# A change to a kernel

A Trainium2 kernel in raw Bass. Each change is traced through the code before it is run; then its result is given, and at the end why.

## The inputs

The reference program's inputs, by name, type and shape:

~~~text
L0_attn_hidden_states: float32 [8, 512, 128]
L0_attn_Wq: float32 [128, 256]
L0_attn_Wk: float32 [128, 256]
L0_attn_Wv: float32 [128, 128]
L0_attn_Wo: float32 [128, 128]
L0_ffn_Wg: float32 [128, 512]
L0_ffn_bg: float32 [512]
L0_ffn_Wu: float32 [128, 512]
L0_ffn_bu: float32 [512]
L0_ffn_Wd: float32 [512, 128]
L0_ffn_bd: float32 [128]
L0_ffn_Wq: float32 [128, 512]
L0_ffn_keys: float32 [4, 64, 2, 64]
L0_ffn_down_embed: float32 [512, 128]
L0_ffn_up_embed: float32 [512, 128]
L1_attn_norm1_w: float32 [128]
L1_attn_norm2_w: float32 [128]
L1_attn_in_proj_w: float32 [128, 512]
L1_attn_in_proj_b: float32 [512]
L1_attn_conv_w: float32 [256, 1, 3]
L1_attn_conv_b: float32 [256]
L1_attn_dt_w: float32 [256, 64]
L1_attn_dt_b: float32 [64]
L1_attn_bp_w: float32 [256, 64]
L1_attn_bp_b: float32 [64]
L1_attn_cp_w: float32 [256, 64]
L1_attn_cp_b: float32 [64]
L1_attn_s2i_w: float32 [64, 256]
L1_attn_s2i_b: float32 [256]
L1_attn_D_param: float32 [256]
L1_attn_out_w: float32 [256, 128]
L1_attn_out_b: float32 [128]
L1_attn_gate_w: float32 [128, 4]
L1_attn_gate_b: float32 [4]
L1_attn_e_w1: float32 [4, 128, 512]
L1_attn_e_b1: float32 [4, 512]
L1_attn_e_w2: float32 [4, 512, 128]
L1_attn_e_b2: float32 [4, 128]
L1_ffn_Wqkv: float32 [6, 128, 3072]
L1_ffn_q_scale: float32 [6, 64]
L1_ffn_k_scale: float32 [6, 64]
L1_ffn_Wo: float32 [6, 1024, 128]
L1_ffn_ln_g: float32 [6, 128]
L1_ffn_ln_b: float32 [6, 128]
L1_ffn_W1: float32 [6, 128, 682]
L1_ffn_b1: float32 [6, 682]
L1_ffn_W2: float32 [6, 341, 128]
L1_ffn_b2: float32 [6, 128]
~~~

## The kernel

This version passes the check below. Parts that the changes do not touch are left out, as marked.

~~~python
from contextlib import ExitStack
import numpy as np
import concourse.bass as bass
from concourse import mybir
from concourse.alu_op_type import AluOpType as ALU
ACT = mybir.ActivationFunctionType
F32 = mybir.dt.float32
BF16 = mybir.dt.bfloat16
AX = mybir.AxisListType
P = 128
SEQS, SEQ = 8, 512
TILE = 128
TILES = SEQ // TILE
DEPTH = 6
HEADS, DH = 16, 64
HALF = DH // 2
LOOK = 32
BAND = LOOK + TILE
FF = 341
FCH = [(0, 128), (128, 128), (256, FF - 256)]
QK_SCALE = 8.0
NORM_MIN = 1e-12
LN_SHIFT = 20
W_QK = 0
W_V = W_QK + 2 * HEADS * DH
W_O = W_V + HEADS * DH
W_1 = W_O + HEADS * DH
W_2 = W_1 + 2 * FF
W_P = W_2 + 3 * P
PAR = {"qA": 0, "qB": 1, "kA": 2, "kB": 3, "g": 4, "b": 5, "b1": 6, "b2": 12}
W_END = W_P + 13
class Signal:
    def __init__(self, sem, per=0):
        self.sem, self.per, self.n = sem, per, 0
    def up(self, ins):
        ins.then_inc(self.sem, 1)
        self.n += 1
    def wait(self, eng, n, turn=0):
        eng.wait_ge(self.sem, turn * self.per + n if self.per else n)
    def wait_own(self, eng, turn=0):
        self.wait(eng, self.n, turn)
    def full(self):
        assert self.n == self.per, (self.n, self.per)
def network(nc, xf, w_dram, tab_dram, const, depth, seqs):
    with ExitStack() as ctx:
        def sb(name, shape, dt=F32):
            return ctx.enter_context(nc.sbuf_tensor("c_" + name, shape, dt))
        def ps(name, shape, dt=F32):
            return ctx.enter_context(nc.psum_tensor("c_" + name, shape, dt))
        def sig(name, per=0):
            return Signal(ctx.enter_context(nc.semaphore("c_" + name)), per)
        ident, ones_mean, ones_head, col = const.ident, const.mean, const.head, const.col
        W = sb("W", [P, W_END])
        base = sb("base", [P, 4, SEQ])
        TC = sb("TC", [P, 2, 2, SEQ])
        TS = sb("TS", [P, 2, 2, SEQ])
        xs = sb("xs", [P, SEQ])
        ab = sb("ab", [P, 2, 2, SEQ])
        sq = sb("sq", [P, 2, SEQ])
        lnr = sb("lnr", [P, SEQ])
# ... lines 61 to 64 left out
        QK = sb("QK", [P, 2, 4, 2, SEQ])
        V = sb("V", [P, TILES, HEADS * DH])
        OT = sb("OT", [P, HEADS // 2, SEQ])
        mx = sb("mx", [P, 2, 4])
        nb = sb("nb", [P, 2, 4])
        sums = sb("sums", [P, 2, 4])
# ... lines 71 to 82 left out
        S = ps("S", [P, 4, 512])
        PAB = ps("PAB", [P, 2, 512])
        PT = ps("PT", [P, 512])
        PX = ps("PX", [P, 512])
        def wqk(kind, g, half):
            c = W_QK + ((kind * 4 + g) * 2 + half) * P
            return W[:, c:c + P]
        def par(name, k=0):
            return W[:, W_P + PAR[name] + k:W_P + PAR[name] + k + 1]
        NS = 16
        weights_in = sig("weights_in")
        base_in = sig("base_in")
        layer_done = sig("layer_done", 1)
        tables = sig("tables", 8)
        zeroed = sig("zeroed")
        shifted = sig("shifted", 2)
        projected = sig("projected", 8)
        copied = sig("copied", 8)
        summed = sig("summed", 8)
        logs = sig("logs", 8)
        rinvs = sig("rinvs", 8)
        prods = sig("prods", 16)
# ... lines 105 to 138 left out
        with nc.Block() as block:
            @block.sync
            def _(sp):
                sp.dma_start(base[:, :, :], tab_dram).then_inc(base_in.sem, 16)
                with sp.Fori(0, depth) as l:
                    layer_done.wait(sp, 0, l * seqs)
                    sp.dma_start(W[:, :], w_dram[bass.ds(l, 1), :, :].rearrange("a p c -> (a p) c")).then_inc(weights_in.sem, 16)
            @block.gpsimd
            def _(pool):
                zeroed.up(nc.gpsimd.memset(Pb[:, :, :, 0:128], 0.0))
                zeroed.up(nc.gpsimd.memset(x1[:, 0:1], 0.0))
                def rotate(u, turn):
                    prods.wait(pool, 2 * u + 2, turn)
                    if u >= 2:
                        qk_ready.wait(pool, u - 1, turn)
                    r = rot[:, u % 2]
                    rotated.up(nc.gpsimd.tensor_tensor(r[:, 0, :], tc_[:, 0, :], ts_[:, 1, :], ALU.subtract))
                    rotated.up(nc.gpsimd.tensor_tensor(r[:, 1, :], tc_[:, 1, :], ts_[:, 0, :], ALU.add))
                def normalise(n, turn):
                    rs_ready.wait(pool, n + 1, turn)
                    lo = 96 if n % 4 else 128
                    p = Pb[:, n % 2, :, lo:]
                    r = rs[:, n % 2, :].unsqueeze(2).broadcast_to([P, 4, 96 + BAND - lo])
                    p_ready.up(nc.gpsimd.tensor_tensor(p, p, r, ALU.mult))
                with pool.Fori(0, depth) as l:
                    with pool.Fori(0, seqs) as s:
                        turn = l * seqs + s
                        for q in (rotated, p_ready):
                            q.n = 0
                        rotate(0, turn)
                        rotate(1, turn)
                        for n in range(NS):
                            normalise(n, turn)
                            if n // 4 < 3 and n % 4 == 1:
                                rotate(2 * (n // 4) + 2, turn)
                            if n // 4 < 3 and n % 4 == 3:
                                rotate(2 * (n // 4) + 3, turn)
                        rotated.full()
                        p_ready.full()
            @block.scalar
            def _(act):
                nc.scalar.preload_act_table_set("natural_log_exp_and_others")
                def halves(u, turn):
                    projected.wait(act, u + 1, turn)
                    if u >= 2:
                        prods.wait(act, 2 * u - 2, turn)
                    if u >= 1:
                        summed.wait(act, u, turn)
                    nc.scalar.activation(ab[:, u % 2], PAB[:, :, :], ACT.Copy)
                    copied.up(nc.scalar.activation(sq[:, :, :], PAB[:, :, :], ACT.Square))
                def inverse_norm(u, turn):
                    summed.wait(act, u + 1, turn)
                    if u >= 2:
                        qk_ready.wait(act, u - 1, turn)
                    if u >= 1:
                        rinvs.wait(act, u, turn)
                    logs.up(nc.scalar.activation(lnr[:, :], PAB[:, 0, :], ACT.Ln, bias=col["tiny"], scale=float(2 ** LN_SHIFT)))
                    logs.wait(act, u + 1, turn)
                    rinvs.up(nc.scalar.activation(rinv[:, u % 2], lnr[:, :], ACT.Exp, bias=col["shift"], scale=-0.5))
                def v_copy(i, turn):
                    v_done.wait(act, i + 1, turn)
                    src = (PT, PX)[i % 2]
                    v_copied.up(nc.scalar.activation(V[:, i // 2, (i % 2) * 512:(i % 2) * 512 + 512], src[:, :], ACT.Copy))
                def exp(n, turn):
                    nb_ready.wait(act, n + 1, turn)
                    if n >= 2:
                        pt_done.wait(act, n - 1, turn)
                        rs_ready.wait(act, n - 1, turn)
                    lo = 0 if n % 4 else LOOK
                    for j in range(4):
                        e = nc.scalar.activation(Pb[:, n % 2, j, 96 + lo:], S[:, j, lo:BAND], ACT.Exp,
                                                 bias=nb[:, n % 2, j:j + 1], scale=QK_SCALE, accum_out=sums[:, n % 2, j:j + 1])
                    exps.up(e)
                def prev_copy(n, turn):
                    if n % 4:
                        pt_done.wait(act, n + 1, turn)
                        if n >= 2:
                            pv_done.wait(act, n - 1, turn)
                        px_copied.up(nc.scalar.activation(PT2s[:, n % 2], PX[:, 256:384].rearrange("p (j q) -> p j q", j=4), ACT.Copy))
                def out_copy(n, turn):
                    g, t = n // 4, n % 4
                    pv_done.wait(act, n + 1, turn)
                    po_copied.up(nc.scalar.activation(OT[:, 2 * g:2 * g + 2, t * TILE:(t + 1) * TILE],
                                                      PX[:, 0:256].rearrange("p (j q) -> p j q", j=2), ACT.Copy))
                zeroed.wait(act, 2)
                with act.Fori(0, depth) as l:
                    with act.Fori(0, seqs) as s:
                        turn = l * seqs + s
                        act.wait_ge(weights_in.sem, l * 16 + 16)
                        mine = (copied, logs, rinvs, v_copied, exps, px_copied, po_copied, squared, lnv, rstd_ready, gelus)
                        for q in mine:
# ... lines 230 to 266 left out
            def _(pe):
                def proj(u, turn):
                    kind, g = unit[u]
                    if u == 0:
                        shifted.wait(pe, 2, turn)
                    else:
                        copied.wait(pe, u, turn)
                        logs.wait(pe, u, turn)
                    nc.tensor.matmul(PAB[:, 0, :], wqk(kind, g, 0), xs[:, :], start=True, stop=True)
                    projected.up(nc.tensor.matmul(PAB[:, 1, :], wqk(kind, g, 1), xs[:, :], start=True, stop=True))
                def sumsq(u, turn):
                    copied.wait(pe, u + 1, turn)
                    nc.tensor.matmul(PAB[:, 0, :], ones_head, sq[:, 0, :], start=True, stop=False)
                    summed.up(nc.tensor.matmul(PAB[:, 0, :], ones_head, sq[:, 1, :], start=False, stop=True))
                def v_proj(i, turn):
                    if i >= 2:
                        v_copied.wait(pe, i - 1, turn)
                    t, h = i // 2, i % 2
                    v_done.up(nc.tensor.matmul((PT, PX)[h][:, :], xs[:, t * TILE:(t + 1) * TILE],
                                               W[:, W_V + h * 512:W_V + h * 512 + 512], start=True, stop=True))
                def scores(n, turn):
# ... lines 288 to 290 left out
                    if n >= 1:
                        exps.wait(pe, n, turn)
                    lo = 0 if t else LOOK
                    k0 = t * TILE - LOOK + lo
                    for j in range(4):
# ... lines 296 to 302 left out
                def turn_probs(n, turn):
                    p_ready.wait(pe, n + 1, turn)
                    if n >= 1:
                        pt_copied.wait(pe, n, turn)
                        po_copied.wait(pe, n, turn)
                    else:
                        v_copied.wait(pe, 8, turn)
                    for j in range(4):
# ... lines 311 to 331 left out
                with pe.Fori(0, depth) as l:
                    with pe.Fori(0, seqs) as s:
                        turn = l * seqs + s
                        pe.wait_ge(weights_in.sem, l * 16 + 16)
                        mine = (projected, summed, v_done, s_done, pt_done, pv_done, wo_done, mean_done, var_done, hg_done, w2_done)
                        for q in mine:
# ... lines 338 to 383 left out
            def _(dve):
                def products(u, turn):
                    kind = unit[u][0]
                    copied.wait(dve, u + 1, turn)
                    if u >= 1:
                        rotated.wait(dve, 2 * u, turn)
                    prods.up(nc.vector.tensor_tensor(tc_[:, :, :], ab[:, u % 2], TC[:, kind], ALU.mult))
                    prods.up(nc.vector.tensor_tensor(ts_[:, :, :], ab[:, u % 2], TS[:, kind], ALU.mult))
                def finish(u, turn):
                    kind, g = unit[u]
                    rotated.wait(dve, 2 * u + 2, turn)
                    rinvs.wait(dve, u + 1, turn)
                    r = rinv[:, u % 2].unsqueeze(1).broadcast_to([P, 2, SEQ])
                    qk_ready.up(nc.vector.scalar_tensor_tensor(out=QK[:, kind, g], in0=r, scalar=1.0 / NORM_MIN,
                                                               in1=rot[:, u % 2], op0=ALU.min, op1=ALU.mult))
                def row_max(n, turn):
                    s_done.wait(dve, n + 1, turn)
                    lo = 0 if n % 4 else LOOK
                    maxed.up(nc.vector.tensor_reduce(mx[:, n % 2], S[:, :, lo:BAND], AX.X, ALU.max))
                    maxed.wait(dve, n + 1, turn)
                    if n >= 2:
                        exps.wait(dve, n - 1, turn)
                    nb_ready.up(nc.vector.tensor_scalar(nb[:, n % 2], mx[:, n % 2], -QK_SCALE, None, ALU.mult))
                def inv_sum(n, turn):
                    exps.wait(dve, n + 1, turn)
                    if n >= 2:
                        p_ready.wait(dve, n - 1, turn)
                    rs_ready.up(nc.vector.reciprocal(rs[:, n % 2], sums[:, n % 2]))
                def pt_copy(n, turn):
                    pt_done.wait(dve, n + 1, turn)
                    if n >= 2:
                        pv_done.wait(dve, n - 1, turn)
                    pt_copied.up(nc.vector.tensor_copy(PTs[:, n % 2], PT[:, :].rearrange("p (j q) -> p j q", j=4)))
                dve.wait_ge(base_in.sem, 16)
                zeroed.wait(dve, 2)
                with dve.Fori(0, depth) as l:
                    dve.wait_ge(weights_in.sem, l * 16 + 16)
                    for kind in range(2):
                        for half in range(2):
                            c = par("kA" if kind else "qA", half)
                            tables.up(nc.vector.tensor_scalar(TC[:, kind, half], base[:, 2 * kind], c, None, ALU.mult))
                            tables.up(nc.vector.tensor_scalar(TS[:, kind, half], base[:, 2 * kind + 1], c, None, ALU.mult))
                    with dve.Fori(0, seqs) as s:
                        turn = l * seqs + s
                        tables.wait(dve, 8, l)
                        mine = (layer_done, shifted, prods, qk_ready, maxed, nb_ready, rs_ready, pt_copied, x1_ready,
                                xs2_ready, centred, xnorm, xn_ready, h_ready)
                        for q in mine:
# ... lines 432 to 470 left out
                        w2_done.wait(dve, 1, turn)
                        layer_done.up(nc.vector.scalar_tensor_tensor(out=src[:, 1:SEQ + 1], in0=PT[:, :], scalar=par("b2"),
                                                                     in1=x1[:, 1:SEQ + 1], op0=ALU.add, op1=ALU.add))
                        layer_done.wait(dve, 1, turn)
                        for q in mine:
                            q.full()
A_Q = 0
A_K = A_Q + HEADS * 32
A_V = A_K + HEADS * 32
A_O = A_V + P
A_G = A_O + P
A_U = A_G + 512
A_D = A_U + 512
A_DOWN = A_D + 512
A_UP = A_DOWN + 512
A_WQT = A_UP + 512
A_KEYS = A_WQT + 512
A_BG = A_KEYS + 256
A_BU = A_BG + 4
A_BD = A_BU + 4
A_END = A_BD + 1
BIG = 1e30
TOP = 8
SPAN = {0: 0, 1: 512, 3: 896, 2: 1024}
SPANS = 1280
def level0(nc, x, w_dram, const, seqs):
    with ExitStack() as ctx:
        def sb(name, shape, dt=F32):
            return ctx.enter_context(nc.sbuf_tensor("a_" + name, shape, dt))
        def sig(name, per=0):
            return Signal(ctx.enter_context(nc.semaphore("a_" + name)), per)
        ident, ones_mean, ones_head, col = const.ident, const.mean, const.head, const.col
        W = sb("W", [P, A_END])
        Wsim = sb("Wsim", [P, 512])
        cen = sb("cen", [P, SEQ])
        csq = sb("csq", [P, SEQ])
        lnv_ = sb("lnv", [P, SEQ])
        rstd = sb("rstd", [P, SEQ])
        xn = sb("xn", [P, SEQ])
        QT = sb("QT", [P, 4, SEQ])
        KT = sb("KT", [P, 4, SEQ])
        V = sb("V", [P, TILES, HEADS, 9])
        AT = sb("AT", [P, 2, SPANS])
# ... lines 514 to 521 left out
        Z = sb("Z", [P, 4])
# ... lines 523 to 527 left out
        D = sb("D", [P, 4, TOP, 64])
        E = sb("E", [P, 4, 512])
        pacc = sb("pacc", [P, 512])
        tot = sb("tot", [P, 1])
        rest = sb("rest", [P, 1])
        M = sb("M", [P, TILES, 512])
        MT = sb("MT", [P, 4, SEQ])
# ... lines 535 to 539 left out
        hT = sb("hT", [P, 4, SEQ])
        gate = sb("gate", [P, SEQ])
        sgate = sb("sgate", [P, SEQ])
        B = ctx.enter_context(nc.psum_tensor("a_B", [P, 8, 512], F32))
        PD = 31 * TILES
        w_in = sig("w_in")
        ones_set = sig("ones_set")
        folded = sig("folded")
        wsim_ready = sig("wsim_ready")
        out_done = sig("out_done", 1)
        mean_done = sig("mean_done", 1)
        centred = sig("centred", 1)
        squared = sig("squared", 1)
        var_done = sig("var_done", 1)
        lnv = sig("lnv", 1)
        rstd_ready = sig("rstd_ready", 1)
        xn_ready = sig("xn_ready", 1)
        act_job = sig("act_job", 9)
        act_out = sig("act_out", 9)
# ... lines 559 to 563 left out
        av_done = sig("av_done", HEADS)
        peer = sig("peer", PD)
        ex8_ready = sig("ex8_ready", TILES)
        e_ready = sig("e_ready", TILES)
# ... lines 568 to 593 left out
        def bank(who, i):
            return B[:, (0 if who == "act" else 3) + i % 3, :]
        with nc.Block() as block:
            @block.sync
            def _(sp):
                sp.dma_start(W[:, :], w_dram).then_inc(w_in.sem, 16)
            @block.gpsimd
            def _(pool):
                ones_set.up(nc.gpsimd.memset(V[:, :, :, :], 1.0))
                both = const.tri.unsqueeze(1).broadcast_to([P, 2, P])
                with pool.Fori(0, seqs) as turn:
                    masked.n = 0
                    for h in range(HEADS):
                        weighed.wait(pool, h + 1, turn)
                        a = AT[:, h % 2, 0:1024].rearrange("p (i t) -> p i t", i=2)[:, :, 0:P]
                        b = AT[:, h % 2, 896:1152].rearrange("p (i t) -> p i t", i=2)
                        masked.up(nc.gpsimd.tensor_tensor(a, a, both, ALU.mult))
                        masked.up(nc.gpsimd.tensor_tensor(b, b, both, ALU.mult))
                    masked.full()
            @block.scalar
            def _(act):
                nc.scalar.preload_act_table_set("natural_log_exp_and_others")
                folded.wait(act, 2)
                wsim_ready.up(nc.scalar.activation(Wsim[:, 0:256], B[:, 0, 0:256], ACT.Copy))
                wsim_ready.up(nc.scalar.activation(Wsim[:, 256:512], B[:, 1, 0:256], ACT.Copy))
                ones_set.wait(act, 1)
                def routing(t, turn):
                    dlt_ready.wait(act, t + 1, turn)
                    ex8_ready.up(nc.scalar.activation(ex8[:, :, :], dlt[:, :, :], ACT.Exp))
                    d_ready.wait(act, t + 1, turn)
                    for h in range(4):
                        mm = nc.scalar.activation(E[:, h, :], D[:, h].rearrange("p a b -> p (a b)"), ACT.Exp, bias=nmax[:, h:h + 1])
                    e_ready.up(mm)
                with act.Fori(0, seqs) as turn:
                    mine = (squared, lnv, rstd_ready, act_out, weighed, ex8_ready, e_ready, gs_ready, oT_ready, mt_ready, gate_ready)
                    for q in mine:
                        q.n = 0
                    centred.wait(act, 1, turn)
                    squared.up(nc.scalar.activation(csq[:, :], cen[:, :], ACT.Square))
                    var_done.wait(act, 1, turn)
                    lnv.up(nc.scalar.activation(lnv_[:, :], B[:, 7, :], ACT.Ln, bias=col["eps5"]))
                    lnv.wait(act, 1, turn)
                    rstd_ready.up(nc.scalar.activation(rstd[:, :], lnv_[:, :], ACT.Exp, scale=-0.5))
                    for i, (_, what, b) in enumerate(for_act):
                        act_job.wait(act, i + 1, turn)
                        src = bank("act", i)
                        if what == "q":
                            act_out.up(nc.scalar.activation(QT[:, b, :], src, ACT.Copy))
                        elif what == "v":
                            act_out.up(nc.scalar.activation(V[:, :, :, 0:8].rearrange("p t h d -> p (t h) d"),
                                                            src.rearrange("p (a d) -> p a d", d=8), ACT.Copy))
                        else:
                            act_out.up(nc.scalar.activation(sg[:, b, :], src, ACT.Silu))
                    for h in range(HEADS):
                        scored.wait(act, h + 1, turn)
                        if h >= 2:
                            av_done.wait(act, h - 1, turn)
                        s = 3 * (h % 2)
                        weighed.up(nc.scalar.activation(AT[:, h % 2, :], B[:, s:s + 3, :].rearrange("p a b -> p (a b)")[:, 0:SPANS],
                                                        ACT.Square, scale=0.25))
                        if h % 4 == 3:
                            routing(h // 4, turn)
                    for c in range(4):
                        gate_done.wait(act, c + 1, turn)
                        gs_ready.up(nc.scalar.activation(gs[:, c, :], B[:, c, :], ACT.Silu, bias=W[:, A_BG + c:A_BG + c + 1]))
                    oT_done.wait(act, 1, turn)
                    oT_ready.up(nc.scalar.activation(oT[:, :], B[:, 0, :], ACT.Copy))
                    for t in range(TILES):
                        mt_done.wait(act, t + 1, turn)
                        mt_ready.up(nc.scalar.activation(MT[:, :, t * TILE:(t + 1) * TILE],
                                                         B[:, 6 + t % 2, :].rearrange("p (b t) -> p b t", b=4), ACT.Copy))
                    ffn_done.wait(act, 1, turn)
                    gate_ready.up(nc.scalar.activation(sgate[:, :], B[:, 2, :], ACT.Silu, bias=W[:, A_BD:A_BD + 1]))
                    for q in mine:
                        q.full()
            @block.tensor
            def _(pe):
                pe.wait_ge(w_in.sem, 16)
                for p in range(2):
                    r = slice(64 * p, 64 * p + 64)
# ... lines 674 to 678 left out
                with pe.Fori(0, seqs) as turn:
# ... lines 680 to 682 left out
                    xin = x[:, bass.ds(turn * SEQ, SEQ)]
                    out_done.wait(pe, 0, turn)
                    mean_done.up(nc.tensor.matmul(B[:, 6, :], ones_mean, xin, start=True, stop=True))
                    squared.wait(pe, 1, turn)
# ... lines 687 to 689 left out
                    for who, what, b in jobs:
                        if who == "act":
# ... lines 692 to 694 left out
                            n_act += 1
                        else:
                            if n_dve >= 3:
                                dve_out.wait(pe, n_dve - 2, turn)
# ... lines 699 to 701 left out
                        if what in "qk":
                            c = (A_Q if what == "q" else A_K) + b * P
                            mm = nc.tensor.matmul(dst, W[:, c:c + P], xn[:, :], start=True, stop=True)
                        elif what == "v":
# ... lines 706 to 708 left out
                        elif what == "sim":
                            mm = nc.tensor.matmul(dst, xn[:, tok], Wsim[:, :], start=True, stop=True)
                        else:
                            mm = nc.tensor.matmul(dst, xn[:, tok], W[:, A_DOWN:A_DOWN + 512], start=True, stop=True)
                        (act_job if who == "act" else dve_job).up(mm)
                    def head_scores(h):
                        if h < 2:
                            act_out.wait(pe, 9, turn)
                            dve_out.wait(pe, 8, turn)
                        else:
                            weighed.wait(pe, h - 1, turn)
                        r = slice(32 * (h % 4), 32 * (h % 4) + 32)
# ... lines 721 to 726 left out
                    def head_values(h):
                        masked.wait(pe, 2 * h + 2, turn)
                        for t in range(TILES):
                            dst = B[:, 6 + t // 2, (t % 2) * 144 + h * 9:(t % 2) * 144 + h * 9 + 9]
                            for i in range(t + 1):
                                a = SPAN[i] + (t - i) * TILE
                                mm = nc.tensor.matmul(dst, AT[:, h % 2, a:a + TILE], V[:, i, h, :], start=i == 0, stop=i == t)
                        av_done.up(mm)
# ... lines 735 to 771 left out
            def _(dve):
                def route(t, turn):
# ... lines 774 to 812 left out
                                                               op0=ALU.mult, op1=ALU.add))
                    peer.wait_own(dve, turn)
                    peer.up(nc.vector.tensor_reduce(tot[:, :], pacc[:, :], AX.X, ALU.add))
                    peer.wait_own(dve, turn)
                    peer.up(nc.vector.tensor_scalar(rest[:, :], tot[:, :], -1.0, 4.0, ALU.mult, ALU.add))
                    peer.wait_own(dve, turn)
                    peer.up(nc.vector.tensor_tensor(pacc[:, 511:512], pacc[:, 511:512], rest[:, :], ALU.add))
                    peer.wait_own(dve, turn)
                    m_ready.up(nc.vector.tensor_tensor(M[:, t, :], pacc[:, :], sg[:, t, :], ALU.mult))
                with dve.Fori(0, seqs) as turn:
                    peer.per = PD
                    mine = (centred, xn_ready, dve_out, d_ready, dlt_ready, m_ready, den_ready, rden_ready, o_ready, h_ready, gated, out_done)
                    for q in mine + (peer,):
                        q.n = 0
                    xin = x[:, bass.ds(turn * SEQ, SEQ)]
                    mean_done.wait(dve, 1, turn)
                    centred.up(nc.vector.tensor_tensor(cen[:, :], xin, B[:, 6, :], ALU.subtract))
                    rstd_ready.wait(dve, 1, turn)
                    xn_ready.up(nc.vector.tensor_tensor(xn[:, :], cen[:, :], rstd[:, :], ALU.mult))
                    for i, (_, what, b) in enumerate(for_dve):
                        dve_job.wait(dve, i + 1, turn)
                        dst = KT[:, b, :] if what == "k" else sim[:, b].rearrange("p g k -> p (g k)")
                        dve_out.up(nc.vector.tensor_copy(dst, bank("dve", i)))
                    dve_out.wait(dve, 8, turn)
                    act_out.wait(dve, 9, turn)
                    nc.vector.memset(tot[:, :], 0.0)
                    for t in range(TILES):
                        route(t, turn)
                    av_done.wait(dve, HEADS, turn)
                    O = [B[:, 6 + b, 0:288].rearrange("p (a d) -> p a d", d=9) for b in range(2)]
# ... lines 843 to 857 left out
                    gated.wait(dve, 1, turn)
                    out_done.up(nc.vector.tensor_tensor(xin, xin, gate[:, :], ALU.add))
                    for q in mine:
                        q.full()
                    peer.full()
STATES, EXPERTS, HID = 64, 4, 512
B_IN = 0
B_DT = B_IN + 512
B_BP = B_DT + 2 * STATES
B_CP = B_BP + 2 * STATES
B_OUT = B_CP + 2 * STATES
B_GW = B_OUT + 2 * P
# ... lines 870 to 873 left out
B_GB = B_B2 + P
B_LT = B_GB + TILES * EXPERTS
B_SEL = B_LT + TILES * EXPERTS * EXPERTS
B_P = B_SEL + EXPERTS * P
BP = {"inb": 0, "conv": 4, "convb": 10, "dtb": 12, "bpb": 13, "cpb": 14, "s2ib": 15, "D": 17, "outb": 19, "n1": 20, "n2": 21, "b1": 22}
B_END = B_P + 22 + EXPERTS * 4
def level1(nc, x, xf, s1, w_dram, const, seqs):
    with ExitStack() as ctx:
        def sb(name, shape, dt=F32):
            return ctx.enter_context(nc.sbuf_tensor("b_" + name, shape, dt))
        def sig(name, per=0):
            return Signal(ctx.enter_context(nc.semaphore("b_" + name)), per)
        ident, ones_mean, ones_head, col = const.ident, const.mean, const.head, const.col
        T = [P, SEQ]
        W = sb("W", [P, B_END])
        cen, csq, lns, rstd, xn, nr, h1 = (sb(n, T) for n in ("cen", "csq", "lns", "rstd", "xn", "nr", "h1"))
        xc = sb("xc", [P, 2, 2 + SEQ])
        ca = sb("ca", [P, 2, SEQ])
        cb = sb("cb", [P, 2, SEQ])
        sgt = sb("sgt", [P, 2, SEQ])
        xm = sb("xm", [P, 2, SEQ])
        S = [STATES, SEQ]
        dt_, omd, db, st, y, yc, ysq, yln, yrs, yn = (sb(n, S) for n in ("dt", "omd", "db", "st", "y", "yc", "ysq", "yln", "yrs", "yn"))
        u1 = sb("u1", [P, 2, SEQ])
        u2 = sb("u2", [P, 2, SEQ])
        x2, x2sq, nr2, h2 = (sb(n, T) for n in ("x2", "x2sq", "nr2", "h2"))
        TE = TILES * EXPERTS
        lg, ls, ex, exs, rank, sel, wt = (sb(n, [P, TE]) for n in ("lg", "ls", "ex", "exs", "rank", "sel", "wt"))
        mxl, zz, rz = (sb(n, [P, TILES]) for n in ("mxl", "zz", "rz"))
        gt, eq = (sb(n, [P, TE, EXPERTS]) for n in ("gt", "eq"))
        wT = sb("wT", [EXPERTS, SEQ])
        gl = sb("gl", [P, 3, SEQ])
        wb = sb("wb", [P, EXPERTS, SEQ])
        hw = sb("hw", [P, 3, SEQ])
        B = ctx.enter_context(nc.psum_tensor("b_B", [P, 8, 512], F32))
        def par(name, k=0, rows=P):
            c = B_P + BP[name] + k
            return W[0:rows, c:c + 1]
        NK = EXPERTS * 4
        w_in = sig("w_in")
        zeroed = sig("zeroed")
        out_done = sig("out_done", 1)
        sums = sig("sums", 6)
        sq_ready = sig("sq_ready", 4)
        lnd = sig("lnd", 4)
        inv = sig("inv", 4)
        cen_ready = sig("cen_ready", 2)
        xn_ready = sig("xn_ready", 1)
        xf_ready = sig("xf_ready", 1)
        n_ready = sig("n_ready", 4)
        in_done = sig("in_done", 4)
        xc_ready = sig("xc_ready", 2)
        gates = sig("gates", 2)
        conv = sig("conv", 6)
        xm_ready = sig("xm_ready", 2)
        dbc = sig("dbc", 3)
        dt_ready = sig("dt_ready", 1)
        ssm = sig("ssm", 5)
# ... lines 932 to 946 left out
        eo_used = sig("eo_used", NK)
        step = sig("step", 1)
        with nc.Block() as block:
            @block.sync
            def _(sp):
                sp.dma_start(W[:, :], w_dram).then_inc(w_in.sem, 16)
            @block.gpsimd
            def _(pool):
                zeroed.up(nc.gpsimd.memset(xc[:, :, 0:2], 0.0))
                zeroed.up(nc.gpsimd.memset(xf[:, :].rearrange("p (s t) -> p s t", s=seqs)[:, :, 0:1], 0.0))
                with pool.Fori(0, seqs) as turn:
                    xf_ready.n = 0
                    xn_ready.wait(pool, 1, turn)
                    xf_ready.up(nc.gpsimd.tensor_copy(xf[:, bass.ds(turn * (SEQ + 1) + 1, SEQ)], xn[:, :]))
                    xf_ready.full()
            @block.scalar
            def _(act):
                nc.scalar.preload_act_table_set("natural_log_exp_and_others")
                act.wait_ge(w_in.sem, 16)
                with act.Fori(0, seqs) as turn:
                    mine = (sq_ready, lnd, inv, gates, xm_ready, dt_ready, ex_ready, gelus)
                    for q in mine:
                        q.n = 0
                    def inverse_root(out, ln_out, src, eps, n):
                        sums.wait(act, n, turn)
                        lnd.up(nc.scalar.activation(ln_out, src, ACT.Ln, bias=eps))
                        lnd.wait_own(act, turn)
                        inv.up(nc.scalar.activation(out, ln_out, ACT.Exp, scale=-0.5))
                    cen_ready.wait(act, 1, turn)
                    sq_ready.up(nc.scalar.activation(csq[:, :], cen[:, :], ACT.Square))
                    inverse_root(rstd[:, :], lns[:, :], B[:, 1, :], col["eps5"], 2)
                    xn_ready.wait(act, 1, turn)
                    sq_ready.up(nc.scalar.activation(csq[:, :], xn[:, :], ACT.Square))
                    inv.wait(act, 1, turn)
                    inverse_root(nr[:, :], lns[:, :], B[:, 2, :], col["eps6"], 3)
                    for b in range(2):
                        in_done.wait(act, 3 + b, turn)
                        gates.up(nc.scalar.activation(sgt[:, b, :], B[:, 5 + b, :], ACT.Sigmoid, bias=par("inb", 2 + b)))
                    for b in range(2):
                        conv.wait(act, 3 * b + 3, turn)
                        xm_ready.up(nc.scalar.activation(xm[:, b, :], ca[:, b, :], ACT.Silu, bias=par("convb", b)))
                    dbc.wait(act, 1, turn)
                    dt_ready.up(nc.scalar.activation(dt_[:, :], B[0:STATES, 0, :], ACT.Sigmoid, bias=par("dtb", 0, STATES)))
                    cen_ready.wait(act, 2, turn)
                    sq_ready.up(nc.scalar.activation(ysq[:, :], yc[:, :], ACT.Square))
                    inverse_root(yrs[:, :], yln[:, :], B[0:STATES, 4, :], col["eps5"][0:STATES, :], 5)
                    x2_ready.wait(act, 1, turn)
                    sq_ready.up(nc.scalar.activation(x2sq[:, :], x2[:, :], ACT.Square))
                    inverse_root(nr2[:, :], lns[:, :], B[:, 0, :], col["eps6"], 6)
                    ls_ready.wait(act, 1, turn)
                    ex_ready.up(nc.scalar.activation(ex[:, :], ls[:, :], ACT.Exp))
                    for k in range(NK):
                        hid.wait(act, k + 1, turn)
                        if k >= 3:
                            hw_ready.wait(act, k - 2, turn)
                        gelus.up(nc.scalar.activation(gl[:, k % 3, :], B[:, k % 3, :], ACT.Gelu, bias=par("b1", k)))
                    for q in mine:
                        q.full()
            @block.tensor
            def _(pe):
                pe.wait_ge(w_in.sem, 16)
                with pe.Fori(0, seqs) as turn:
                    mine = (sums, in_done, dbc, s2i, out_p, logits, wt_done, wb_done, hid, eo_used)
                    for q in mine:
                        q.n = 0
                    mean_s = const.mean64
                    out_done.wait(pe, 0, turn)
                    sums.up(nc.tensor.matmul(B[:, 0, :], ones_mean, x[:, bass.ds(turn * SEQ, SEQ)], start=True, stop=True))
                    sq_ready.wait(pe, 1, turn)
# ... lines 1016 to 1052 left out
                    def result(k):
                        hw_ready.wait(pe, k + 1, turn)
                        eo_used.up(nc.tensor.matmul(B[:, 7, :], W[:, B_W2 + k * P:B_W2 + (k + 1) * P], hw[:, k % 3, :],
                                                    start=False, stop=k == NK - 1, skip_group_check=True))
# ... lines 1057 to 1059 left out
                        hid.up(nc.tensor.matmul(B[:, k % 3, :], W[:, B_W1 + k * P:B_W1 + (k + 1) * P], h2[:, :], start=True, stop=True))
                        if k >= 2:
                            result(k - 2)
                    result(NK - 2)
                    result(NK - 1)
                    for q in mine:
                        q.full()
            @block.vector
            def _(dve):
                dve.wait_ge(w_in.sem, 16)
                zeroed.wait(dve, 2)
                TT, STT, TSC = nc.vector.tensor_tensor, nc.vector.scalar_tensor_tensor, nc.vector.tensor_scalar
                with dve.Fori(0, seqs) as turn:
                    mine = (cen_ready, xn_ready, n_ready, xc_ready, conv, ssm, u_ready, x2_ready, ls_ready, route, wT_ready, wb_ready,
                            hw_ready, out_done)
                    for q in mine:
                        q.n = 0
                    sums.wait(dve, 1, turn)
                    cen_ready.up(TT(cen[:, :], x[:, bass.ds(turn * SEQ, SEQ)], B[:, 0, :], ALU.subtract))
                    inv.wait(dve, 1, turn)
                    xf_ready.wait(dve, 0, turn)
                    xn_ready.up(TT(xn[:, :], cen[:, :], rstd[:, :], ALU.mult))
                    xn_ready.wait(dve, 1, turn)
# ... lines 1083 to 1148 left out
                    route.wait_own(dve, turn)
                    route.up(nc.vector.reciprocal(rz[:, :], zz[:, :]))
                    route.wait_own(dve, turn)
                    route.up(TT(wt[:, :].rearrange("p (t e) -> p t e", t=TILES), exs[:, :].rearrange("p (t e) -> p t e", t=TILES),
                                rz[:, :].unsqueeze(2).broadcast_to([P, TILES, EXPERTS]), ALU.mult))
                    wt_done.wait(dve, 1, turn)
                    wT_ready.up(nc.vector.tensor_copy(wT[:, :], B[0:EXPERTS, 2, :]))
# ... lines 1156 to 1164 left out
                    eo_used.wait(dve, NK, turn)
                    out_done.up(TT(s1[:, bass.ds(turn * SEQ, SEQ)], x2[:, :], B[:, 7, :], ALU.add))
                    for q in mine:
                        q.full()
C_ID, C_MEAN, C_HEAD, C_M64, C_TRI, C_COL = (i * P for i in range(6))
COLS = {"tiny": 2.0 ** -64, "shift": LN_SHIFT / 2 * float(np.log(2.0)), "eps5": 1e-5, "eps6": 1e-6}
C_END = C_COL + len(COLS)
class Constants:
    def __init__(self, c32, c16):
        self.ident = c32[:, C_ID:C_ID + P]
        self.mean = c32[:, C_MEAN:C_MEAN + P]
        self.head = c32[:, C_HEAD:C_HEAD + P]
        self.mean64 = c32[0:STATES, C_M64:C_M64 + P]
        self.tri = c32[:, C_TRI:C_TRI + P]
        self.col = {n: c32[:, C_COL + i:C_COL + i + 1] for i, n in enumerate(COLS)}
        self.identb = c16[:, 0:P]
        self.mask = c16[:, P:P + BAND]
def keep(nc, pairs):
    with ExitStack() as ctx:
        stored = ctx.enter_context(nc.semaphore("kept"))
        with nc.Block() as block:
            @block.sync
            def _(sp):
                for dram, sbuf in pairs:
                    sp.dma_start(dram, sbuf).then_inc(stored, 16)
                sp.wait_ge(stored, 16 * len(pairs))
def result(nc, x_kept, s1_kept, xf, out_dram, seqs):
    with ExitStack() as ctx:
        def sb(name):
            return ctx.enter_context(nc.sbuf_tensor("d_" + name, [P, seqs * SEQ], F32))
        def sig(name):
            return Signal(ctx.enter_context(nc.semaphore("d_" + name)))
        x, s1, g = sb("x"), sb("s1"), sb("g")
        loads = [ctx.enter_context(nc.semaphore(f"d_load{i}")) for i in range(seqs)]
        gates, prod, total, stored = sig("silu"), sig("product"), sig("total"), sig("stored")
        part = [slice(i * SEQ, (i + 1) * SEQ) for i in range(seqs)]
        with nc.Block() as block:
            @block.scalar
            def _(act):
                for i in range(seqs):
                    f = xf[:, i * (SEQ + 1) + 1:(i + 1) * (SEQ + 1)]
                    gates.up(nc.scalar.activation(g[:, part[i]], f, ACT.Silu))
            @block.vector
            def _(dve):
                for i in range(seqs):
                    gates.wait(dve, i + 1)
                    dve.wait_ge(loads[i], 32)
                    prod.up(nc.vector.tensor_tensor(g[:, part[i]], g[:, part[i]], s1[:, part[i]], ALU.mult))
                    prod.wait(dve, i + 1)
                    total.up(nc.vector.tensor_tensor(g[:, part[i]], g[:, part[i]], x[:, part[i]], ALU.add))
            @block.sync
            def _(sp):
                for i in range(seqs):
                    sp.dma_start(s1[:, part[i]], s1_kept[:, part[i]]).then_inc(loads[i], 16)
                    sp.dma_start(x[:, part[i]], x_kept[:, part[i]]).then_inc(loads[i], 16)
                for i in range(seqs):
                    total.wait(sp, i + 1)
                    sp.dma_start(out_dram[:, part[i]], g[:, part[i]]).then_inc(stored.sem, 16)
                sp.wait_ge(stored.sem, 16 * seqs)
def program(nc, x_dram, wa, wb, wc, tab, c32_dram, c16_dram, out_dram):
    with ExitStack() as ctx:
        def sb(name, shape, dt=F32, at=ctx):
            return at.enter_context(nc.sbuf_tensor(name, shape, dt))
# ... lines 1228 to 1230 left out
        x_kept = nc.dram_tensor("x_kept", (P, SEQS * SEQ), F32).ap()
        s1_kept = nc.dram_tensor("s1_kept", (P, SEQS * SEQ), F32).ap()
        loaded = ctx.enter_context(nc.semaphore("loaded"))
# ... lines 1234 to 1239 left out
                def _(sp):
                    sp.dma_start(x[:, :], x_dram).then_inc(loaded, 16)
                    sp.dma_start(c32[:, :], c32_dram).then_inc(loaded, 16)
                    sp.dma_start(c16[:, :], c16_dram).then_inc(loaded, 16)
                    sp.wait_ge(loaded, 48)
# ... lines 1245 to 1249 left out
def rows(a):
    return a.reshape(-1, P, a.shape[1]).transpose(1, 0, 2).reshape(P, -1)
def pack_level0(d):
    W = np.zeros((P, A_END), np.float32)
# ... lines 1254 to 1267 left out
    W[:, A_BD] = f["bd"]
    return W
def pack_level1(d):
    W = np.zeros((P, B_END), np.float32)
# ... lines 1272 to 1281 left out
    W[:, B_GB:B_GB + TILES * EXPERTS] = np.tile(a["gate_b"], (P, TILES))
    before = np.tril(np.ones((EXPERTS, EXPERTS)), -1).reshape(1, -1)
    W[:, B_LT:B_LT + TILES * EXPERTS * EXPERTS] = np.tile(before, (P, TILES))
    for e in range(EXPERTS):
        W[e, B_SEL + e * P:B_SEL + (e + 1) * P] = 1
    def put(name, block, height=P):
        c = B_P + BP[name]
        W[0:height, c:c + block.shape[1]] = block
# ... lines 1290 to 1295 left out
    put("b1", a["e_b1"].reshape(EXPERTS * 4, P).T)
    return W
def pack_network(d):
    a = {n[7:]: v for n, v in d.items() if n.startswith("L1_ffn_")}
    W = np.zeros((DEPTH, P, W_END), np.float32)
# ... lines 1301 to 1311 left out
    for i, name in enumerate(("qA", "qB", "kA", "kB")):
        s = a["q_scale" if i < 2 else "k_scale"]
        h = HALF * (i % 2)
        W[:, :, W_P + PAR[name]] = np.tile(s[:, h:h + HALF], (1, 4))
    W[:, :, W_P + PAR["g"]] = a["ln_g"]
    W[:, :, W_P + PAR["b"]] = a["ln_b"]
    W[:, :, W_P + PAR["b2"]] = a["b2"]
    return W
def rotary_tables():
    f = np.float32
    half = np.arange(0, DH, 2, dtype=f)
    inv_freq = f(1.0) / f(10000.0) ** (half / f(DH))
    t = np.arange(SEQ, dtype=f)
    angle = t[:, None] * inv_freq[None, :]
    base = (half + f(0.4 * DH)) / f(1.4 * DH)
    scale = base[None, :] ** ((t - f(SEQ // 2)) / f(LOOK // 2))[:, None]
    c, s = np.cos(angle), np.sin(angle)
    tables = np.stack([c * scale, s * scale, c / scale, s / scale]).astype(f)
    return np.tile(tables.transpose(2, 0, 1), (4, 1, 1))
def constants():
    c = np.zeros((P, C_END), np.float32)
    c[:, C_ID:C_ID + P] = np.eye(P)
    c[:, C_MEAN:C_MEAN + P] = 1.0 / P
    c[:, C_HEAD:C_HEAD + P] = np.kron(np.eye(4), np.ones((HALF, HALF)))
    c[:, C_M64:C_M64 + P] = 1.0 / STATES
    c[:, C_TRI:C_TRI + P] = np.triu(np.ones((P, P)))
    for i, v in enumerate(COLS.values()):
        c[:, C_COL + i] = v
    return c
def constants16():
    import ml_dtypes
    i, k = np.arange(P)[:, None], np.arange(BAND)[None, :]
    mask = np.where((k >= i) & (k <= i + LOOK), 0.0, -BIG)
    return np.concatenate([np.eye(P), mask], 1).astype(ml_dtypes.bfloat16)
def kernel(**inputs):
# ... lines 1347 to 1361 left out
    for name, a in arrays.items():
        a = np.ascontiguousarray(a)
        given[f"in_{name}"] = a
        args.append(nc.dram_tensor(f"in_{name}", a.shape, mybir.dt.from_np(a.dtype), kind="ExternalInput").ap())
    out = nc.dram_tensor("out", (P, SEQS * SEQ), F32, kind="ExternalOutput").ap()
# ... lines 1367 to 1371 left out
~~~

## The check

Each version is built for the chip and then run in the instruction-level simulator with its race detector on. The run must end, and the outputs must be finite and agree with the reference within bounds. A version can fail by a data race, a semaphore race, a deadlock, NaN or inf, wrong values, a read of memory that it has not written, or a refusal by the build. The simulator fills memory that was never written with NaN and refuses most reads of bytes that still belong to an earlier tile. The race detector takes semaphore waits and drains, with what follows from them, as order. Queue order serves between TensorE's matmuls and transposes, except in the row-tile case below; on another engine it does not order a compute instruction's write after an earlier compute instruction's read, whatever the distance. It also counts as data races, when nothing orders them, two engines on one PSUM bank and 32-partition quadrant, reads included; two matmuls from different row tiles of one tiling mode into one bank and quadrant; and two Pool instructions in which different Q7 cores both read or both write the same 16 partitions, the cores being counted from each operand's start partition. A wait on an engine's compute instruction covers its earlier compute instructions. Most reads of SBUF or PSUM bytes last written under another tensor's name are refused, padding included.

## Change 1, to the kernel above

~~~diff
--- before.py
+++ after.py
@@ -30,13 +30,17 @@
 PAR = {"qA": 0, "qB": 1, "kA": 2, "kB": 3, "g": 4, "b": 5, "b1": 6, "b2": 12}
 W_END = W_P + 13
 class Signal:
-    def __init__(self, sem, per=0):
-        self.sem, self.per, self.n = sem, per, 0
+    def __init__(self, sem, per=0, primed=0):
+        self.sem, self.per, self.primed, self.n = sem, per, primed, 0
+    def prime(self, ins):
+        assert self.primed
+        ins.then_inc(self.sem, 1)
     def up(self, ins):
         ins.then_inc(self.sem, 1)
         self.n += 1
     def wait(self, eng, n, turn=0):
-        eng.wait_ge(self.sem, turn * self.per + n if self.per else n)
+        assert n + self.primed > 0
+        eng.wait_ge(self.sem, turn * self.per + (n + self.primed) if self.per else n)
     def wait_own(self, eng, turn=0):
         self.wait(eng, self.n, turn)
     def full(self):
@@ -47,8 +51,8 @@
             return ctx.enter_context(nc.sbuf_tensor("c_" + name, shape, dt))
         def ps(name, shape, dt=F32):
             return ctx.enter_context(nc.psum_tensor("c_" + name, shape, dt))
-        def sig(name, per=0):
-            return Signal(ctx.enter_context(nc.semaphore("c_" + name)), per)
+        def sig(name, per=0, primed=0):
+            return Signal(ctx.enter_context(nc.semaphore("c_" + name)), per, primed)
         ident, ones_mean, ones_head, col = const.ident, const.mean, const.head, const.col
         W = sb("W", [P, W_END])
         base = sb("base", [P, 4, SEQ])
@@ -92,7 +96,7 @@
         NS = 16
         weights_in = sig("weights_in")
         base_in = sig("base_in")
-        layer_done = sig("layer_done", 1)
+        layer_done = sig("layer_done", 1, 1)
         tables = sig("tables", 8)
         zeroed = sig("zeroed")
         shifted = sig("shifted", 2)
@@ -414,6 +418,7 @@
                     if n >= 2:
                         pv_done.wait(dve, n - 1, turn)
                     pt_copied.up(nc.vector.tensor_copy(PTs[:, n % 2], PT[:, :].rearrange("p (j q) -> p j q", j=4)))
+                layer_done.prime(nc.vector.memset(mx[:, :, :], 0.0))
                 dve.wait_ge(base_in.sem, 16)
                 zeroed.wait(dve, 2)
                 with dve.Fori(0, depth) as l:
@@ -497,8 +502,8 @@
     with ExitStack() as ctx:
         def sb(name, shape, dt=F32):
             return ctx.enter_context(nc.sbuf_tensor("a_" + name, shape, dt))
-        def sig(name, per=0):
-            return Signal(ctx.enter_context(nc.semaphore("a_" + name)), per)
+        def sig(name, per=0, primed=0):
+            return Signal(ctx.enter_context(nc.semaphore("a_" + name)), per, primed)
         ident, ones_mean, ones_head, col = const.ident, const.mean, const.head, const.col
         W = sb("W", [P, A_END])
         Wsim = sb("Wsim", [P, 512])
@@ -546,7 +551,7 @@
         ones_set = sig("ones_set")
         folded = sig("folded")
         wsim_ready = sig("wsim_ready")
-        out_done = sig("out_done", 1)
+        out_done = sig("out_done", 1, 1)
         mean_done = sig("mean_done", 1)
         centred = sig("centred", 1)
         squared = sig("squared", 1)
@@ -819,8 +824,8 @@
                     peer.up(nc.vector.tensor_tensor(pacc[:, 511:512], pacc[:, 511:512], rest[:, :], ALU.add))
                     peer.wait_own(dve, turn)
                     m_ready.up(nc.vector.tensor_tensor(M[:, t, :], pacc[:, :], sg[:, t, :], ALU.mult))
+                out_done.prime(nc.vector.memset(tot[:, :], 0.0))
                 with dve.Fori(0, seqs) as turn:
-                    peer.per = PD
                     mine = (centred, xn_ready, dve_out, d_ready, dlt_ready, m_ready, den_ready, rden_ready, o_ready, h_ready, gated, out_done)
                     for q in mine + (peer,):
                         q.n = 0
@@ -881,8 +886,8 @@
     with ExitStack() as ctx:
         def sb(name, shape, dt=F32):
             return ctx.enter_context(nc.sbuf_tensor("b_" + name, shape, dt))
-        def sig(name, per=0):
-            return Signal(ctx.enter_context(nc.semaphore("b_" + name)), per)
+        def sig(name, per=0, primed=0):
+            return Signal(ctx.enter_context(nc.semaphore("b_" + name)), per, primed)
         ident, ones_mean, ones_head, col = const.ident, const.mean, const.head, const.col
         T = [P, SEQ]
         W = sb("W", [P, B_END])
@@ -902,6 +907,7 @@
         mxl, zz, rz = (sb(n, [P, TILES]) for n in ("mxl", "zz", "rz"))
         gt, eq = (sb(n, [P, TE, EXPERTS]) for n in ("gt", "eq"))
         wT = sb("wT", [EXPERTS, SEQ])
+        spare = sb("spare", [P, 1])
         gl = sb("gl", [P, 3, SEQ])
         wb = sb("wb", [P, EXPERTS, SEQ])
         hw = sb("hw", [P, 3, SEQ])
@@ -912,14 +918,14 @@
         NK = EXPERTS * 4
         w_in = sig("w_in")
         zeroed = sig("zeroed")
-        out_done = sig("out_done", 1)
+        out_done = sig("out_done", 1, 1)
         sums = sig("sums", 6)
         sq_ready = sig("sq_ready", 4)
         lnd = sig("lnd", 4)
         inv = sig("inv", 4)
         cen_ready = sig("cen_ready", 2)
         xn_ready = sig("xn_ready", 1)
-        xf_ready = sig("xf_ready", 1)
+        xf_ready = sig("xf_ready", 1, 1)
         n_ready = sig("n_ready", 4)
         in_done = sig("in_done", 4)
         xc_ready = sig("xc_ready", 2)
@@ -953,6 +959,7 @@
             @block.gpsimd
             def _(pool):
                 zeroed.up(nc.gpsimd.memset(xc[:, :, 0:2], 0.0))
+                xf_ready.prime(nc.gpsimd.memset(spare[:, :], 0.0))
                 zeroed.up(nc.gpsimd.memset(xf[:, :].rearrange("p (s t) -> p s t", s=seqs)[:, :, 0:1], 0.0))
                 with pool.Fori(0, seqs) as turn:
                     xf_ready.n = 0
@@ -1066,6 +1073,7 @@
                         q.full()
             @block.vector
             def _(dve):
+                out_done.prime(nc.vector.memset(rz[:, :], 0.0))
                 dve.wait_ge(w_in.sem, 16)
                 zeroed.wait(dve, 2)
                 TT, STT, TSC = nc.vector.tensor_tensor, nc.vector.scalar_tensor_tensor, nc.vector.tensor_scalar
~~~

### Trace

1. The diff, hunk by hunk.
- `Signal`: a new field `primed` and a method `prime`, which increments the semaphore without touching `n`. `wait` now asserts `n + self.primed > 0`, and adds `primed` to the target when `per` is set.
- The three local `sig` helpers (network, level0, level1) pass `primed` on.
- Network: `layer_done` becomes `sig("layer_done", 1, 1)`; VectorE gets a memset of `mx` [P,2,4] ahead of `base_in`.
- Level0: `out_done` is primed by a VectorE memset of `tot` [P,1] before the loop; `peer.per = PD` goes away.
- Level1: `out_done` is primed by a VectorE memset of `rz` [P,TILES]. `xf_ready` is primed by a Pool memset of the new `spare` [P,1], placed between the two `zeroed` memsets.
- No PSUM bank, tensor shape or compute index changes.

2. Arithmetic of `wait`. For a signal with `primed=0` and `per>0`, the target is `turn*per + (n+0)`, unchanged. With `per=0` the target stays `n`, so `zeroed`, `base_in` and `folded` are unaffected. None of the primed signals has `per=0`, so the missing `primed` in that branch loses nothing. `result` has its own `sig(name)` calling `Signal(sem)`, which still works through the defaults.

3. Does the new assertion stop the build on some wait at n=0? Smallest arguments of the printed waits:
- Pool `rotate`: `qk_ready.wait(pool, u - 1)` under `u >= 2` gives 1; `prods` starts at 2.
- ScalarE: `prods.wait(act, 2 * u - 2)` gives 2; `summed.wait(act, u)` and `rinvs.wait(act, u)` sit under `u >= 1`; `pt_done`, `rs_ready` and `pv_done` at n-1 under `n >= 2` give 1.
- TensorE: `copied` and `logs` at u are in the else branch of `u == 0`; `v_copied.wait(pe, i - 1)` at i=2 gives 1; `exps.wait(pe, n)` is under `n >= 1`.
- VectorE: `rotated.wait(dve, 2 * u)` gives 2 at u=1; `exps` and `p_ready` at n-1 give 1.
- Level0: `av_done` and `weighed` at h-1 under h>=2 give 1; `dve_out.wait(pe, n_dve - 2)` under `n_dve >= 3` gives 1.
- Level1: `hw_ready.wait(act, k - 2)` at k=3 gives 1; `lnd.wait_own` follows `lnd.up`.

The waits with literal 0 are `layer_done.wait(sp, 0, ...)`, `out_done.wait(pe, 0, turn)` twice and `xf_ready.wait(dve, 0, turn)`. These are exactly the four primed signals, so each asserts 1 > 0.

4. The assertion and `wait_own`. `peer.wait_own` passes `self.n`, which would be 0 if it came before the first `up` of a turn. The printed tail of `route` alternates wait and up, and has ups before it. The head of `route` in level0 and the first waits of `conv`, `ssm` and `route` in level1 are left out, so the first call's count there cannot be read; no guess is made.

5. `layer_done` by hand, `seqs` = 8, depth 6. VectorE's memset of `mx` completes and the semaphore is 1. SP at l=0 waits for 0+0+1 = 1, met. It loads `W`; VectorE then passes `weights_in` >= 16. Turn 0 ends with one `up`: 2. `layer_done.wait(dve, 1, turn)` targets 0+1+1 = 2, met only by that increment. At l=3, SP waits for 24+1 = 25, which is the prime plus 24 turns. At l=5 it waits for 41, prime plus 40. Last turn 47: the wait is 49 and the total is 1+48 = 49. `full()` compares n=1 to per=1, as `prime` leaves `n` alone.

6. Could the prime be stuck behind something that needs it? It stands ahead of `dve.wait_ge(base_in.sem, 16)` and `zeroed.wait(dve, 2)`, so it waits for nothing. SP issues the `base` load before its wait. No cycle arises.

7. Is the `mx` memset ordered with the first `tensor_reduce` into `mx[:, 0]`? Queue order need not be relied on: memset, `layer_done` 1, SP wait, DMA to `W`, `weights_in` 16, `dve.wait_ge(weights_in.sem, l * 16 + 16)`, then the reduce. A full [P,2,4] VectorE memset in SBUF is a legal operand, and the zeros are overwritten before `nb` reads `mx`.

8. Level0 `out_done`. Prime gives 1. TensorE turn 0 waits for 1, turn 4 for 5, turn 7 for 8. VectorE's closing `up` brings it to 2 after turn 0, 5 after turn 3 and 8 after turn 6, so each wait still means that the previous turn is finished. Only VectorE increments it. Before turn 0's `up`, VectorE has passed `mean_done`, which itself follows TensorE's wait, so the prime is ordered before that increment.

9. `tot` is written by the prime memset, again by `nc.vector.memset(tot[:, :], 0.0)` in the loop, then by `tensor_reduce`. The second write comes after `mean_done.wait(dve, 1, turn)`, whose matmul follows the wait for the prime. The two writes are ordered by semaphore and the value is the same 0.0.

10. Removal of `peer.per = PD`. Construction is `peer = sig("peer", PD)` with `PD = 31 * TILES` = 124, and the helper puts its second argument into `per`. The deleted line assigned the value already there, and no printed line changes it. `q.n = 0` for `mine + (peer,)` remains and so does `peer.full()`. The targets stay turn*124 + n.

11. Level1 `out_done`. The memset of `rz` stands before `dve.wait_ge(w_in.sem, 16)`. TensorE waits for turn+1, then issues the mean matmul; VectorE waits `sums` 1. The reciprocal into `rz` comes much later in that chain, so the overwrite is ordered. Turn 7: TensorE waits for 8 = 1 + 7 ups. `full()` sees n=1.

12. `xf_ready`. Pool memsets `spare`: 1. VectorE turn 0 waits for 1, writes `xn`, raises `xn_ready`; Pool copies `xn` and raises it to 2. VectorE at turn 1 waits for 1+0+1 = 2, so `xn` is not overwritten before Pool has read it. Turn 7 waits for 8 = 1 + 7 copies. Had the wait not been shifted by the prime, one copy could have been outrun; `(n + self.primed)` shifts it.

13. Pool neighbours. `spare` sits between memsets of `xc` and `xf`, three different tensors, so no bytes are shared. All start at partition 0, so each Q7 core keeps its own partitions as the Trainium skill's GPSIMD reference maps them. `zeroed` still receives two increments, and `zeroed.wait(dve, 2)` still means both. The first copy into `xf` follows `xn_ready`, which follows VectorE's `zeroed` and `xf_ready` waits. `spare` is never read, and is only 4 bytes per partition before padding; the level1 total cannot be formed because `B_END` is partly hidden, and the growth is small.

14. Does a level start its memsets while the previous level still uses the same bytes? Each level's new memset is inside its own `nc.Block()`, in VectorE or Pool program order with memsets and DMAs that already opened those blocks. The calling lines of `program` are left out, and whatever separates the blocks covers these writes as it covers the opening load of `W`.

15. Weighing. Every printed target moves by one together with one extra increment on the same engine, and each prime precedes anything that could block it. The riskiest new access is the unsemaphored-looking rewrite of `tot` after the prime, closed by `mean_done.wait(dve, 1, turn)`. What remains is a hidden `wait_own` at n=0 tripping the assertion, a build failure. The printed lines give no such call, so the forecast is that this version should pass.

Verdict before the run: it passes the check (chance of passing: 86 in 100).

### Result

The version passed the check.

## Why change 1 passed

A near version deadlocked:

~~~text
DeadlockException: Deadlock detected!
simulate(): machine quiescent with 12 timeline(s) still parked — deadlock:
  Core 0: DVE waits for PE, PE waits for DVE.
  The program has branches, so an instruction said to be still to come may never run.
  Core 0: DVE is stuck at I-3673 (FusedRegOps, just before kernel.py:834): a_mean_done (Sem106) is 0 and must be >= 1. PE I-388 (Matmult, kernel.py:690) would add 1, but comes 1 instruction after I-3665, where PE is stuck.
  Core 0: PE is stuck at I-3665 (FusedRegOps, just before kernel.py:690): a_out_done (Sem105) is 0 and must be >= 1. DVE I-1250 (TensorTensor, kernel.py:864) would add 1, but comes 232 instructions after I-3673, where DVE is stuck.
[cut]
~~~

From that version to this one:

~~~diff
--- before.py
+++ after.py
@@ -825,6 +825,6 @@
                     peer.wait_own(dve, turn)
                     m_ready.up(nc.vector.tensor_tensor(M[:, t, :], pacc[:, :], sg[:, t, :], ALU.mult))
+                out_done.prime(nc.vector.memset(tot[:, :], 0.0))
                 with dve.Fori(0, seqs) as turn:
-                    peer.per = PD
                     mine = (centred, xn_ready, dve_out, d_ready, dlt_ready, m_ready, den_ready, rden_ready, o_ready, h_ready, gated, out_done)
                     for q in mine + (peer,):
~~~

The change moves the wait target of four signals up by one. `wait` now asks for `turn * self.per + (n + self.primed)`, so TensorE's `out_done.wait(pe, 0, turn)` in `level0` asks for 1 at turn 0, where the passing kernel asked for 0 and was met at once. The only increment that can meet it before any turn has ended is `out_done.prime(nc.vector.memset(tot[:, :], 0.0))`. That line stands before VectorE's loop, and so before `mean_done.wait(dve, 1, turn)`.

The near version lacks that line but has the raised target. Its message shows the cycle: `a_out_done` is 0 and must be >= 1 just before TensorE's I-388, whose completion would raise `a_mean_done`. VectorE waits for `a_mean_done` >= 1, while its own increment of `a_out_done`, I-1250, comes 232 instructions later.

With the prime in place the value is 1 + turn when each turn begins, so turn 7 waits for 8 = 1 + 7. The deciding rule comes from the code (target and increments must shift together), and the message confirms it. The other differing line, `peer.per = PD`, changes nothing: `sig("peer", PD)` already stores 31 * 4 = 124. `layer_done`, level1's `out_done` and `xf_ready` are primed in the same way. A variant without one of those primes is not run.

On a chip. No chip run of this version is shown, and a pass in the simulator leaves that open.

The trace in hindsight. The forecast was right. Step 8 decided it: prime gives 1, turn 0 waits for 1, turn 7 for 8. Steps 5, 11 and 12 do the same for the other three signals. On recounting, the numbers hold. One sentence of step 14 is wrong: it places VectorE's new memsets in program order with memsets and DMAs that already opened the blocks, but those DMAs are issued by the sync engine and the printed VectorE code of the three levels has no opening memset. Only the Pool memset of `spare` has such neighbours in its own queue. Step 4 left the hidden first `wait_own` calls open, and the passing result settles that none trips the assertion. Step 14 rested on the left-out lines of `program`, and the result shows that the simulator found no conflict there. Step 15 named the rewrite of `tot` as the riskiest access; the near run shows that the presence of the prime memset's increment mattered more.

To carry over. When a wait helper is given an offset for a primed semaphore, list every signal declared as primed and find for each exactly one extra increment, placed before any wait of its own engine that depends on the primed wait's engine.
